# Moving the full-fp32 slices of the low-rank factor stage and the point where the first factor is finished

A Trainium2 kernel in raw Bass, reviewed for correctness before it was run.

## The reference

~~~python
import numpy as np
import jax
import jax.numpy as jnp
def _softmax(x, axis=-1):
    return jax.nn.softmax(x, axis=axis)
def _gelu(x):
    return jax.nn.gelu(x, approximate=True)
def _silu(x):
    return jax.nn.silu(x)
def _sigmoid(x):
    return jax.nn.sigmoid(x)
def _layernorm(x, axis=-1, eps=1e-05):
    m = jnp.mean(x, axis=axis, keepdims=True)
    v = jnp.var(x, axis=axis, keepdims=True)
    return (x - m) / jnp.sqrt(v + eps)
def _scatter_add(tgt, idx, src, axis=0):
    return tgt.at[idx].add(src)
def _segment_sum(src, seg, n):
    return jax.ops.segment_sum(src, seg, n)
kernel_name = 'mk_adaln_ffn_d1_seqx_r2_b68b1d'
def setup_inputs(seed: int=0):
    np.random.seed(seed)
    _w = jnp.asarray
    def _rec_inputs():
        import jax
        import jax.numpy as jnp
        _rk = jax.random.key(seed)
        x = -0.0002928 + 1 * jax.random.normal(jax.random.fold_in(_rk, 1), (8, 1024, 512), jnp.float32)
        _lenS = 1024 - jax.random.randint(jax.random.fold_in(_rk, 7), (8,), 0, max(1, 1024 // 4) + 1, jnp.int32)
        _lenS2 = 1024 - jax.random.randint(jax.random.fold_in(_rk, 8), (8,), 0, max(1, 1024 // 4) + 1, jnp.int32)
        cond_1024 = -0.00356592 + 0.997978 * jax.random.normal(jax.random.fold_in(_rk, 11), (8, 512), jnp.float32)
        return (x, cond_1024)
    x, cond_1024 = _rec_inputs()
    def _L0_cond_setup():
        import jax, jax.numpy as jnp
        import numpy as np
        B, T, D = (128, 32, 512)
        ADA, INTER, RANK = (512, 512, 8)
        LN_EPS = 1e-05
        def _layernorm(x, g, b):
            mu = jnp.mean(x, axis=-1, keepdims=True)
            var = jnp.var(x, axis=-1, keepdims=True)
            return (x - mu) * jax.lax.rsqrt(var + LN_EPS) * g + b
        key = jax.random.key(seed)
        ks = jax.random.split(key, 9)
        return {'x': jax.random.normal(ks[0], (B, T, D), dtype=jnp.float32), 'ada_emb': jax.random.normal(ks[1], (B, ADA), dtype=jnp.float32), 'base_layer': jax.random.normal(ks[2], (D, D), dtype=jnp.float32), 'w1': jax.random.normal(ks[3], (ADA, INTER), dtype=jnp.float32) * 0.02, 'b1': jnp.zeros((INTER,), dtype=jnp.float32), 'w2': jax.random.normal(ks[4], (INTER, 2 * D * RANK), dtype=jnp.float32) * 0.02, 'b2': jnp.zeros((2 * D * RANK,), dtype=jnp.float32), 'ln_g': jnp.ones((ADA,), dtype=jnp.float32), 'ln_b': jnp.zeros((ADA,), dtype=jnp.float32)}
    _L0_cond_all = _L0_cond_setup()
    _L0_cond_in = {k: v for k, v in _L0_cond_all.items() if k in ('base_layer', 'w1', 'b1', 'w2', 'b2', 'ln_g', 'ln_b')}
    del _L0_cond_all
    def _L0_ffn_setup():
        import jax, jax.numpy as jnp
        import numpy as np
        FP8_MAX = 448.0
        def quant_fp8(x):
            amax = jnp.max(jnp.abs(x)).astype(jnp.float32)
            scale = jnp.minimum(FP8_MAX / jnp.maximum(amax, 1e-12), FP8_MAX)
            x_fp8 = jnp.clip(x * scale, -FP8_MAX, FP8_MAX).astype(jnp.float8_e4m3fn)
            return (x_fp8, 1.0 / scale)
        key = jax.random.key(seed)
        k1, k2, k3 = jax.random.split(key, 3)
        B, S, IN, OUT = (4, 4096, 512, 512)
        input = jax.random.normal(k1, (B, S, IN), dtype=jnp.float32)
        bound = 1.0 / np.sqrt(IN)
        weight = jax.random.uniform(k2, (OUT, IN), dtype=jnp.float32, minval=-bound, maxval=bound)
        bias = jax.random.uniform(k3, (OUT,), dtype=jnp.float32, minval=-bound, maxval=bound)
        return {'input': input, 'weight': weight, 'bias': bias}
    _L0_ffn_all = _L0_ffn_setup()
    _L0_ffn_in = {k: v for k, v in _L0_ffn_all.items() if k in ('weight', 'bias')}
    del _L0_ffn_all
    return {'x': x, 'cond_1024': cond_1024, 'L0_cond_base_layer': _L0_cond_in['base_layer'], 'L0_cond_w1': _L0_cond_in['w1'], 'L0_cond_b1': _L0_cond_in['b1'], 'L0_cond_w2': _L0_cond_in['w2'], 'L0_cond_b2': _L0_cond_in['b2'], 'L0_cond_ln_g': _L0_cond_in['ln_g'], 'L0_cond_ln_b': _L0_cond_in['ln_b'], 'L0_ffn_weight': _L0_ffn_in['weight'], 'L0_ffn_bias': _L0_ffn_in['bias']}
def reference(x, cond_1024, L0_cond_base_layer, L0_cond_w1, L0_cond_b1, L0_cond_w2, L0_cond_b2, L0_cond_ln_g, L0_cond_ln_b, L0_ffn_weight, L0_ffn_bias):
    import jax
    import jax.numpy as jnp
    def _L0_cond_ref(x, ada_emb, base_layer, w1, b1, w2, b2, ln_g, ln_b):
        import jax, jax.numpy as jnp
        import numpy as np
        B, T, D = (128, 32, 512)
        ADA, INTER, RANK = (512, 512, 8)
        LN_EPS = 1e-05
        def _layernorm(x, g, b):
            mu = jnp.mean(x, axis=-1, keepdims=True)
            var = jnp.var(x, axis=-1, keepdims=True)
            return (x - mu) * jax.lax.rsqrt(var + LN_EPS) * g + b
        b, t, d = x.shape
        ae = _layernorm(ada_emb, ln_g, ln_b)
        h = jax.nn.gelu(ae @ w1 + b1, approximate=False)
        xw = h @ w2 + b2
        x_a, x_b = jnp.split(xw, 2, axis=-1)
        x_a = x_a.reshape(b, d, RANK)
        x_b = x_b.reshape(b, d, RANK)
        layer = base_layer[None, :, :] + jnp.einsum('bdr,bkr->bdk', x_a, x_b)
        out = jnp.einsum('btc,bco->bto', x, layer)
        return x + out
    def _L0_ffn_ref(input, weight, bias):
        import jax, jax.numpy as jnp
        import numpy as np
        FP8_MAX = 448.0
        def quant_fp8(x):
            amax = jnp.max(jnp.abs(x)).astype(jnp.float32)
            scale = jnp.minimum(FP8_MAX / jnp.maximum(amax, 1e-12), FP8_MAX)
            x_fp8 = jnp.clip(x * scale, -FP8_MAX, FP8_MAX).astype(jnp.float8_e4m3fn)
            return (x_fp8, 1.0 / scale)
        prev_shape = input.shape
        x2d = input.reshape(-1, weight.shape[1])
        w_fp8, w_scale = quant_fp8(weight)
        x_fp8, x_scale = quant_fp8(x2d)
        acc = jnp.matmul(x_fp8.astype(jnp.float32), w_fp8.astype(jnp.float32).T)
        out2d = (acc * (x_scale * w_scale) + bias).astype(jnp.bfloat16)
        out = out2d.reshape(*prev_shape[:-1], weight.shape[0]).astype(input.dtype)
        return out
    x = x + _L0_ffn_ref(_L0_cond_ref(x, cond_1024, L0_cond_base_layer, L0_cond_w1, L0_cond_b1, L0_cond_w2, L0_cond_b2, L0_cond_ln_g, L0_cond_ln_b), L0_ffn_weight, L0_ffn_bias)
    return x
_drawn_inputs = setup_inputs
def setup_inputs(seed=0):
    import zlib
    import numpy as np
    out = dict(_drawn_inputs(seed))
    spreads = {'L0_cond_b1': (0.0, 0.1),
     'L0_cond_b2': (0.0, 0.1),
     'L0_cond_ln_g': (1.0, 0.2),
     'L0_cond_ln_b': (0.0, 0.385)}
    factors = {'L0_ffn_bias': 29.165}
    for name, (base, spread) in spreads.items():
        noise = np.random.default_rng([zlib.crc32(name.encode()), seed]).standard_normal(out[name].shape)
        drawn = base * np.exp(spread * noise) if base else spread * noise
        out[name] = jnp.asarray(drawn.astype(out[name].dtype))
    for name, factor in factors.items():
        out[name] = (out[name] * factor).astype(out[name].dtype)
    return out
~~~

## The kernel before

This version passed the check below.

~~~python
import concourse.bass as bass
from concourse import mybir
from contextlib import ExitStack
B, T, D = 8, 1024, 512
RANK = 8
P = 128
KC = D // P
N = 512
HALVES = T // N
CHUNK = KC * N
SIDES = 2
SLICES = SIDES * RANK
WHOLE = [2, 5]
SPLIT = [n for n in range(SLICES) if n not in WHOLE]
BR = B * RANK
QUAD = 32
PER_STACK = QUAD // RANK
STACKS = B // PER_STACK
LN_EPS = 1e-5
FP8_MAX = 448.0
HALF_STEP = 8.0
KEEP_MASK = -16
TO_SMALLEST_STEP = 1.5 * 2.0 ** (23 - 9)
def adaln_ffn(nc, x, cond, base, w1, b1, w2, b2, ln_g, ln_b, w, bias, out):
    f32, f32r, bf16, i16 = mybir.dt.float32, mybir.dt.float32r, mybir.dt.bfloat16, mybir.dt.int16
    ALU, ACT, AX = mybir.AluOpType, mybir.ActivationFunctionType, mybir.AxisListType
    LAST = B - 1
    ctx = ExitStack()
    with ctx:
        def sb(name, shape, dt, scope=ctx):
            return scope.enter_context(nc.sbuf_tensor(name, shape, dt))
        def sem(name):
            return ctx.enter_context(nc.semaphore(name))
        y = sb("y", [P, B, KC, T], f32)
        w_q = sb("w_q", [P, KC, D], bf16)
        ident = sb("ident", [P, P], f32)
        ones_row = sb("ones_row", [1, P], f32)
        rank_mask = sb("rank_mask", [P, B], f32)
        b1_col = sb("b1_col", [P, KC], f32)
        g_col = sb("g_col", [P, KC], f32)
        lb_col = sb("lb_col", [P, KC], f32)
        bias_col = sb("bias_col", [P, KC], f32)
        tile_max = sb("tile_max", [P, 2 * B * HALVES], f32)
        part_max = sb("part_max", [P, 1], f32)
        w_part_max = sb("w_part_max", [P, 1], f32)
        w_max = sb("w_max", [P, 1], f32)
        all_max = sb("all_max", [1, 1], f32)
        sc = sb("sc", [P, 10], f32)
        w_scale, w_unscale, y_scale, unscale = (sc[:, n:n + 1] for n in (2, 3, 6, 8))
        w1_sb = y[:, LAST, 0:2, :].rearrange("p a (k n) -> p (a k) n", n=D)
        cond_sb = y[0:B, LAST, 2, 0:D]
        early = ExitStack()
        with early:
            h_spread = sb("h_spread", [P, KC, RANK, P], f32r, early)
            b2_sb = sb("b2_sb", [RANK, SIDES, D], f32, early)
            spread_b2 = sb("spread_b2", [RANK, B, RANK], f32, early)
            spread_rows = sb("spread_rows", [P, STACKS, P // QUAD, QUAD], f32, early)
            ae = sb("ae", [B, D], f32, early)
            bands = sb("bands", [P, P // QUAD, STACKS, PER_STACK], f32, early)
            h_whole = sb("h_whole", [P, KC, len(WHOLE), BR], f32, early)
            ln_stats = sb("ln_stats", [B, nc.vector.BN_STATS_DIM], f32, early)
            ln_mv = sb("ln_mv", [B, nc.vector.BN_AGGR_DIM], f32, early)
            ln_s = sb("ln_s", [B, 3], f32, early)
            ae_t = sb("ae_t", [P, KC, B], f32, early)
            h_t = sb("h_t", [P, KC, B], f32, early)
            h_hi = sb("h_hi", [P, KC, B], f32r, early)
        mid = ExitStack()
        with mid:
            layer_hi = sb("layer_hi", [P, KC, D], f32r, mid)
            layer_lo = sb("layer_lo", [P, KC, D], f32r, mid)
            layer_sum = [sb(f"layer_sum{g}", [P, KC, D // 2], f32, mid) for g in range(2)]
            products = layer_sum[0][:, :, :].rearrange("p (s a) n -> p s (a n)", s=SIDES)
            base_sb = sb("base_sb", [P, KC, D], f32, mid)
            a_stack = sb("a_stack", [P, STACKS, D], f32r, mid)
            b_stack = sb("b_stack", [P, STACKS, D], f32r, mid)
            a_own = sb("a_own", [P, D], f32r, mid)
            part_hi, part_lo = zip(*[[sb(f"part_{which}{n}", [P, KC, N], f32r, mid) for which in ("hi", "lo")]
                                     for n in range(2)])
        late = ExitStack()
        with late:
            scaled = sb("scaled", [P, 2, T], f32, late)
            ffn = [scaled[:, j // 2, T // 2 * (j % 2):T // 2 * (j % 2 + 1)].bitcast(bf16) for j in range(KC)]
            pattern = sb("pattern", [P, 2, 2 * T], i16, late)
            resid_a = sb("resid_a", [P, 3, 2, T], f32, late)
            head = sb("head", [P, N], f32, late)
            resid_b = sb("resid_b", [P, 2, 2, T], f32, late)
            y_q = [sb(f"y_q{n}", [P, KC, T], bf16, late) for n in range(2)]
        ps = ctx.enter_context(nc.psum_tensor("ps", [P, 8, N], f32))
        ps_t, ps_h = ps[:, 0, :], ps[:, 1, :]
        PRODUCT_BANK = 4
        FACTOR_BANK = (6, 2)
        ps_bcast, ps_row = ps[:, 4, 0:1], ps[0:1, 4, P:2 * P]
        cond_in = sem("cond_in")
        small_in = sem("small_in")
        w1_in = sem("w1_in")
        b2_in = sem("b2_in")
        base_in = sem("base_in")
        w_in = sem("w_in")
        w2_in = [sem(f"w2_in{n}") for n in range(4)]
        x_in = [sem(f"x_in{n}") for n in range(2)]
        x0_in = sem("x0_in")
        resid_in = [sem(f"resid_in{n}") for n in range(2)]
        consts = sem("consts")
        spread_steps = sem("spread_steps")
        own = sem("own")
        ln_var = sem("ln_var")
        ln_std = sem("ln_std")
        ae_ready = sem("ae_ready")
        ae_moved = sem("ae_moved")
        ae_t_ready = sem("ae_t_ready")
        h_sum = sem("h_sum")
        h_ready = sem("h_ready")
        spread_ready = sem("spread_ready")
        w2_hi = sem("w2_hi")
        w2_lo = sem("w2_lo")
        w2_used = sem("w2_used")
        product_kept = sem("product_kept")
        factor_mm = sem("factor_mm")
        stack_hi = sem("stack_hi")
        stack_lo = sem("stack_lo")
        spread_zero = sem("spread_zero")
        head_kept = sem("head_kept")
        base_ready = sem("base_ready")
        own_ready = sem("own_ready")
        layer_mm = sem("layer_mm")
        layer_summed = sem("layer_summed")
        layer_hi_ready = sem("layer_hi_ready")
        layer_lo_ready = sem("layer_lo_ready")
        x_hi = sem("x_hi")
        x_lo = sem("x_lo")
        y_mm = sem("y_mm")
        y_kept = sem("y_kept")
        y_maxed = sem("y_maxed")
        wait_carrier = sem("wait_carrier")
        w_part_ready = sem("w_part_ready")
        w_max_ready = sem("w_max_ready")
        w_scale_ready = sem("w_scale_ready")
        w_scaled = sem("w_scaled")
        w_steps = sem("w_steps")
        w_q_ready = sem("w_q_ready")
        max_steps = sem("max_steps")
        part_max_ready = sem("part_max_ready")
        max_row = sem("max_row")
        all_max_ready = sem("all_max_ready")
        max_bcast = sem("max_bcast")
        scale_ready = sem("scale_ready")
        unscale_ready = sem("unscale_ready")
        y_scaled = sem("y_scaled")
        q_rounded = sem("q_rounded")
        q_cut = sem("q_cut")
        q_ready = sem("q_ready")
        ffn_mm = sem("ffn_mm")
        ffn_ready = sem("ffn_ready")
        added = sem("added")
        stored = sem("stored")
        def high_half(ap):
            return ap.bitcast(i16).rearrange("p k (n two) -> p k n two", two=2)[:, :, :, 1]
        def w2_slice(n):
            return y[:, n // 2, 2 * (n % 2):2 * (n % 2) + 2, :].rearrange("p a (k n) -> p (a k) n", n=N)
        def w2_half(n, j):
            return w2_slice(n)[:, 2 * j:2 * j + 2, :]
        w_stage = y[:, LAST, 0:2, :]
        w_pattern = y[:, LAST, 2:3, :].rearrange("p a n -> p (a n)").bitcast(i16).rearrange("p (k n) -> p k n", k=2)
        def resid(t, h):
            if isinstance(t, int) and t == 0:
                return y[:, LAST, 2 * h:2 * h + 2, :]
            if isinstance(t, int) and 2 * t + h < 7:
                half = 2 * t + h - 2
                return resid_a[:, half, :, :] if half < 3 else resid_b[:, half - 3, :, :]
            return y[:, t - 3, 0:2, :] if h else y[:, t - 4, 2:4, :]
        A_DONE = 8
        block = ctx.enter_context(nc.Block())
        @block.sync
        def _(sp):
            sp.dma_start(cond_sb, cond).then_inc(cond_in, 16)
            sp.dma_start(w1_sb, w1).then_inc(w1_in, 16)
            for dst, src in ((g_col[:, :], ln_g), (lb_col[:, :], ln_b),
                             (b1_col[:, :], b1), (bias_col[:, :], bias)):
                sp.dma_start(dst, src).then_inc(small_in, 16)
            sp.dma_start(b2_sb[:, :, :], b2).then_inc(b2_in, 16)
            for n in range(4):
                sp.dma_start(w2_slice(n), w2[n]).then_inc(w2_in[n], 16)
            for n in range(4, SLICES):
                sp.wait_ge(w2_in[n % 4], 16 * (n // 4))
                if n == SLICES - 2:
                    sp.wait_ge(spread_ready, 1)
                sp.dma_start(w2_slice(n), w2[n]).then_inc(w2_in[n % 4], 16)
            sp.wait_ge(w2_used, 4)
            sp.dma_start(y[:, 0, :, 0:N], x[0, :, :, 0:N]).then_inc(x_in[0], 16)
            sp.wait_ge(w2_used, 2 * WHOLE[-1] + 2)
            sp.dma_start(base_sb[:, :, :], base).then_inc(base_in, 16)
            sp.dma_start(y[:, 0, :, N:T], x[0, :, :, N:T]).then_inc(x0_in, 16)
            def load_x(b, par, before):
                sp.wait_ge(w2_used, 4 * b + 4)
                if before is not None:
                    sp.wait_ge(x_in[par], before)
                sp.dma_start(y[:, b, :, :], x[b]).then_inc(x_in[par], 16)
            load_x(1, 1, None)
            sp.wait_ge(w2_used, 2 * SLICES)
            sp.dma_start(w_stage, w).then_inc(w_in, 16)
            for b in range(2, B):
                if b == LAST:
                    sp.wait_ge(w_q_ready, 1)
                load_x(b, b % 2, 16 * (b // 2))
            sp.wait_ge(layer_hi_ready, 2 * B)
            sp.wait_ge(layer_lo_ready, 2 * B)
            def load_resid(t, h):
                sp.dma_start(resid(t, h), x[t - 1, :, 2 * h:2 * h + 2, :]).then_inc(resid_in[t % 2], 16)
            load_resid(1, 0)
            load_resid(1, 1)
            load_resid(2, 0)
            sp.wait_ge(y_mm, 4 * LAST + 2)
            load_resid(2, 1)
            sp.wait_ge(resid_in[1], 32)
            load_resid(3, 0)
            for t in range(B):
                if t + 3 < B:
                    sp.wait_ge(q_rounded, KC * (t + 1) + 2)
                    load_resid(t + 3, 1)
                if t + 4 < B:
                    sp.wait_ge(q_rounded, KC * (t + 1) + 4)
                    sp.wait_ge(resid_in[t % 2], 16 * (t + 2 + t % 2))
                    load_resid(t + 4, 0)
                for h in range(2):
                    if t < B - 1:
                        sp.wait_ge(added, 4 * t + 2 * h + 2)
                        sp.dma_start(out[t - 1 if t else LAST, :, 2 * h:2 * h + 2, :], resid(t, h)).then_inc(stored, 16)
            for j in range(KC):
                sp.wait_ge(added, 4 * LAST + j + 1)
                sp.dma_start(out[LAST - 1, :, j, :], resid(LAST, j // 2)[:, j % 2, :]).then_inc(stored, 16)
            sp.wait_ge(stored, 16 * (2 * (B - 1) + KC))
        @block.gpsimd
        def _(pool):
            pool.memset(ident[:, :], 0.0).then_inc(consts, 1)
            pool.memset(ones_row[:, :], 1.0).then_inc(consts, 1)
            pool.memset(bands[:, :, :, :], 1.0).then_inc(consts, 1)
            pool.memset(spread_b2[:, :, :], 0.0).then_inc(spread_steps, 1)
            pool.memset(spread_rows[:, :, :, :], 0.0).then_inc(spread_steps, 1)
            pool.wait_ge(consts, 3)
            pool.affine_select(out=ident[:, :], in_=ident[:, :], compare_op=ALU.not_equal, fill=1.0, base=0,
                               pattern=[[-1, P]], channel_multiplier=1).then_inc(consts, 1)
            pool.memset(h_spread[:, :, :, :].bitcast(f32), 0.0).then_inc(spread_zero, 1)
            pool.memset(h_whole[:, :, :, :], 0.0).then_inc(spread_zero, 1)
            pool.affine_select(out=bands[:, :, :, :], in_=bands[:, :, :, :], compare_op=ALU.is_ge, fill=0.0,
                               base=0, pattern=[[-QUAD, P // QUAD], [0, STACKS], [-RANK, PER_STACK]],
                               channel_multiplier=1).then_inc(consts, 1)
            pool.wait_ge(consts, 5)
            pool.affine_select(out=bands[:, :, :, :], in_=bands[:, :, :, :], compare_op=ALU.is_ge, fill=0.0,
                               base=RANK - 1, pattern=[[QUAD, P // QUAD], [0, STACKS], [RANK, PER_STACK]],
                               channel_multiplier=-1).then_inc(consts, 1)
            pool.wait_ge(spread_steps, 2)
            pool.affine_select(out=spread_b2[:, :, :], in_=spread_b2[:, :, :], compare_op=ALU.not_equal, fill=1.0,
                               base=0, pattern=[[0, B], [-1, RANK]], channel_multiplier=1)\
                .then_inc(spread_steps, 1)
            for part in range(2):
                pool.wait_ge(spread_steps, 3 + part)
                pool.affine_select(out=spread_rows[:, :, :, :], in_=spread_rows[:, :, :, :],
                                   compare_op=ALU.not_equal, fill=1.0, base=-BR * part,
                                   pattern=[[-QUAD, STACKS], [0, P // QUAD], [-1, QUAD]], channel_multiplier=1)\
                    .then_inc(spread_steps, 1)
            pool.wait_ge(w_part_ready, 1)
            pool.partition_all_reduce(w_max[:, :], w_part_max[:, :], P, bass.bass_isa.ReduceOp.max)\
                .then_inc(w_max_ready, 1)
        @block.scalar
        def _(act):
            act.wait_ge(ln_var, 1)
            act.activation(ln_s[:, 1:2], ln_s[:, 0:1], ACT.Sqrt).then_inc(ln_std, 1)
            def split_w2(i):
                n = SPLIT[i]
                act.wait_ge(w2_in[n % 4], 16 * (n // 4 + 1))
                for j in range(2):
                    if i >= 2:
                        act.wait_ge(w2_used, 2 * SPLIT[i - 2] + j + 1)
                    act.activation(part_hi[i % 2][:, 2 * j:2 * j + 2, :], w2_half(n, j), ACT.Copy).then_inc(w2_hi, 1)
            for i in range(2):
                split_w2(i)
            for m in range(KC):
                act.wait_ge(h_sum, KC)
                act.activation(h_t[:, m, :], ps_h[:, B * m:B * (m + 1)], ACT.Gelu,
                               bias=b1_col[:, m:m + 1]).then_inc(h_ready, 1)
            def keep_product(s):
                act.wait_ge(w2_used, 2 * RANK * (s + 1))
                act.activation(products[:, s, :], ps[:, PRODUCT_BANK + s, :], ACT.Copy).then_inc(product_kept, 1)
            def split_x(b, h, par):
                if isinstance(b, int) and b == 0:
                    act.wait_ge(w2_used, 2 * (SLICES - 1 + h))
                else:
                    act.wait_ge(y_mm, 4 * b + 2 * h - 2)
                if isinstance(b, int) and b == 0 and h == 1:
                    act.wait_ge(x0_in, 16)
                else:
                    act.wait_ge(x_in[par], 16 * ((b + 2 - par) // 2) if isinstance(b, int) else 8 * (b - par) + 16)
                act.activation(part_hi[h][:, :, :], y[:, b, :, N * h:N * (h + 1)], ACT.Copy).then_inc(x_hi, 1)
            def keep_y(b, h, g, first_bank, waited=False):
                if not waited:
                    act.wait_ge(y_mm, 4 * b + 2 * h + g + 1)
                    if not isinstance(b, int):
                        act.sem_inc(wait_carrier, 1)
                bank = first_bank + 2 * g
                act.activation(y[:, b, 2 * g:2 * g + 2, N * h:N * (h + 1)], ps[:, bank:bank + 2, :],
                               ACT.Copy).then_inc(y_kept, 1)
            def split_layer(b, g):
                act.wait_ge(layer_summed, 2 * b + g + 1)
                if not (isinstance(b, int) and b == 0):
                    act.wait_ge(y_mm, 4 * b - 1 + g)
                act.activation(layer_hi[:, :, D // 2 * g:D // 2 * (g + 1)], layer_sum[g][:, :, :],
                               ACT.Copy).then_inc(layer_hi_ready, 1)
            def batch(b, par):
                split_x(b, 1, par)
                keep_y(b, 0, 0, 4 * par)
                split_x(b + 1, 0, 1 - par)
                keep_y(b, 0, 1, 4 * par, waited=True)
                for g in range(2):
                    split_layer(b + 1, g)
                    keep_y(b, 1, g, 4 * par, waited=True)
            for i in range(2, A_DONE):
                split_w2(i)
            keep_product(0)
            split_w2(A_DONE)
            act.wait_ge(factor_mm, STACKS)
            act.activation(a_stack[:, :, :], ps[:, FACTOR_BANK[0]:FACTOR_BANK[0] + STACKS, :], ACT.Copy)\
                .then_inc(stack_hi, 1)
            for i in range(A_DONE + 1, len(SPLIT)):
                split_w2(i)
            split_x(0, 0, 0)
            keep_product(1)
            for s in range(STACKS):
                act.wait_ge(factor_mm, STACKS + s + 1)
                act.activation(b_stack[:, s, :], ps[:, FACTOR_BANK[1] + s, :], ACT.Copy).then_inc(stack_hi, 1)
            for g in range(2):
                split_layer(0, g)
            batch(0, 0)
            act.wait_ge(w_scale_ready, 1)
            act.activation(w_stage, w_stage, ACT.Copy, scale=w_scale).then_inc(w_scaled, 1)
            with act.Fori(0, (B - 2) // 2) as i:
                batch(2 * i + 1, 1)
                batch(2 * i + 2, 0)
            split_x(LAST, 1, 1)
            act.wait_ge(y_maxed, 4 * LAST + 1)
            act.activation(head[:, :], ps[:, 4, :], ACT.Copy).then_inc(head_kept, 1)
            def scale_y(t, h):
                act.activation(y[:, t - 1, 2 * h:2 * h + 2, :], y[:, t - 1, 2 * h:2 * h + 2, :], ACT.Copy,
                               scale=y_scale).then_inc(y_scaled, 1)
            def finish_ffn(t, j):
                act.wait_ge(ffn_mm, (1, 3, 3, 4)[j] if isinstance(t, int) and t == 0 else 4 * t + j + 1)
                if not (isinstance(t, int) and t == 0):
                    act.wait_ge(added, 4 * t + j - 3)
                act.activation(ffn[j], ps[:, 2 * j:2 * j + 2, :].rearrange("p a n -> p (a n)"), ACT.Identity,
                               bias=bias_col[:, j:j + 1], scale=unscale).then_inc(ffn_ready, 1)
            def second(t, last=False):
                if isinstance(t, int) and t == 0:
                    for j in range(KC):
                        finish_ffn(t, j)
                    for h in range(2):
                        scale_y(t + 2, h)
                    return
                for h in range(2):
                    finish_ffn(t, 2 * h)
                    finish_ffn(t, 2 * h + 1)
                    if not last:
                        scale_y(t + 2, h)
            act.wait_ge(scale_ready, 1)
            act.wait_ge(head_kept, 1)
            act.wait_ge(y_kept, 4 * LAST)
            for c in range(KC):
                if c >= 2:
                    act.wait_ge(q_rounded, c - 1)
                act.activation(scaled[:, c % 2, 0:N], head[:, :] if c == 0 else ps[:, 4 + c, :], ACT.Copy,
                               scale=y_scale).then_inc(y_scaled, 1)
                act.activation(scaled[:, c % 2, N:T], ps[:, c, :], ACT.Copy, scale=y_scale).then_inc(y_scaled, 1)
            for h in range(2):
                scale_y(1, h)
            act.wait_ge(unscale_ready, 1)
            second(0)
            with act.Fori(1, B - 2) as t:
                second(t)
            second(B - 2, last=True)
            second(LAST, last=True)
        @block.vector
        def _(dve):
            count = [0]
            def then(instruction):
                count[0] += 1
                instruction.then_inc(own, 1)
                dve.wait_ge(own, count[0])
            dve.wait_ge(cond_in, 16)
            then(dve.bn_stats(out=ln_stats[:, :], in_=cond_sb))
            then(dve.bn_aggr(out=ln_mv[:, :], in_=ln_stats[:, :]))
            dve.tensor_scalar(ln_s[:, 0:1], ln_mv[:, 1:2], LN_EPS, None, ALU.add).then_inc(ln_var, 1)
            dve.wait_ge(ln_std, 1)
            then(dve.reciprocal(ln_s[:, 2:3], ln_s[:, 1:2]))
            dve.tensor_scalar(ae[:, :], cond_sb, ln_mv[:, 0:1], ln_s[:, 2:3], ALU.subtract, ALU.mult)\
                .then_inc(ae_ready, 1)
            dve.wait_ge(small_in, 16 * 4)
            for k in range(KC):
                dve.wait_ge(ae_moved, KC)
                dve.tensor_scalar(ae_t[:, k, :], ps_t[:, B * k:B * (k + 1)], g_col[:, k:k + 1], lb_col[:, k:k + 1],
                                  ALU.mult, ALU.add).then_inc(ae_t_ready, 1)
            def split_w2(i, j):
                dve.wait_ge(w2_hi, 2 * i + j + 1)
                dve.tensor_tensor(part_lo[i % 2][:, 2 * j:2 * j + 2, :], w2_half(SPLIT[i], j),
                                  part_hi[i % 2][:, 2 * j:2 * j + 2, :].bitcast(f32), ALU.subtract).then_inc(w2_lo, 1)
            split_w2(0, 0)
            split_w2(0, 1)
            split_w2(1, 0)
            dve.wait_ge(h_ready, KC)
            then(dve.tensor_copy(h_hi[:, :, :], h_t[:, :, :]))
            dve.wait_ge(spread_zero, 2)
            for r in range(RANK):
                dve.tensor_copy(h_spread[:, :, r, r:BR:RANK], h_hi[:, :, :].bitcast(f32))
                last = dve.tensor_tensor(h_spread[:, :, r, BR + r:P:RANK], h_t[:, :, :], h_hi[:, :, :].bitcast(f32),
                                         ALU.subtract)
            for i, n in enumerate(WHOLE):
                last = dve.tensor_copy(h_whole[:, :, i, n % RANK:BR:RANK], h_t[:, :, :])
            last.then_inc(spread_ready, 1)
            dve.wait_ge(consts, 6)
            dve.tensor_reduce(rank_mask[:, :], bands[:, :, :, :].rearrange("p q s n -> p (s n) q"), AX.X, ALU.add)\
                .then_inc(own, 1)
            count[0] += 1
            def stack_low(stack, s, bank, first, rows):
                at = stack[first:first + rows, s, :]
                return dve.tensor_tensor(at, ps[first:first + rows, bank, :], at.bitcast(f32), ALU.subtract)
            def own_rows(b):
                stack = a_stack[:, b // PER_STACK, :] if isinstance(b, int) else \
                    a_stack[:, bass.ds(b // PER_STACK, 1), :].rearrange("p a n -> p (a n)")
                dve.tensor_scalar(a_own[:, :], stack.bitcast(f32), rank_mask[:, b:b + 1] if isinstance(b, int)
                                  else rank_mask[:, bass.ds(b, 1)], None, ALU.mult).then_inc(own_ready, 1)
            def split_x(b, h):
                dve.wait_ge(x_hi, 2 * b + h + 1)
                dve.tensor_tensor(part_lo[h][:, :, :], y[:, b, :, N * h:N * (h + 1)],
                                  part_hi[h][:, :, :].bitcast(f32), ALU.subtract).then_inc(x_lo, 1)
            def sum_layer(b, first_bank):
                for g in range(2):
                    dve.wait_ge(layer_mm, 2 * b + g + 1)
                    if not (isinstance(b, int) and b == 0):
                        dve.wait_ge(layer_hi_ready, 2 * b + g - 1)
                    bank = first_bank + 2 * g
                    dve.tensor_tensor(layer_sum[g][:, :, :], ps[:, bank:bank + 2, :].rearrange("p a (c n) -> p (a c) n", c=2),
                                      base_sb[:, :, D // 2 * g:D // 2 * (g + 1)],
                                      ALU.add).then_inc(layer_summed, 1)
            def split_layer(b, g):
                dve.wait_ge(layer_hi_ready, 2 * b + g + 1)
                dve.tensor_tensor(layer_lo[:, :, D // 2 * g:D // 2 * (g + 1)], layer_sum[g][:, :, :],
                                  layer_hi[:, :, D // 2 * g:D // 2 * (g + 1)].bitcast(f32), ALU.subtract)\
                    .then_inc(layer_lo_ready, 1)
            def max_y(b, h, g):
                if isinstance(b, int) and b == LAST:
                    dve.wait_ge(y_mm, 4 * b + 2 * h + g + 1)
                    bank = 4 * (1 - h) + 2 * g
                    src = ps[:, bank:bank + 2, :]
                else:
                    dve.wait_ge(y_kept, 4 * b + 2 * h + g + 1)
                    src = y[:, b, 2 * g:2 * g + 2, N * h:N * (h + 1)]
                at = 4 * b + 2 * h + g
                dve.tensor_reduce(tile_max[:, at:at + 1] if isinstance(b, int) else tile_max[:, bass.ds(at, 1)],
                                  src, AX.XY, ALU.max,
                                  apply_absolute_value=True).then_inc(y_maxed, 1)
            step = [0]
            def w_then(instruction):
                step[0] += 1
                instruction.then_inc(w_steps, 1)
                dve.wait_ge(w_steps, step[0])
            def weight_scale():
                dve.wait_ge(w_in, 16)
                dve.tensor_reduce(w_part_max[:, :], w_stage, AX.XY, ALU.max, apply_absolute_value=True)\
                    .then_inc(w_part_ready, 1)
                dve.wait_ge(w_max_ready, 1)
                w_then(dve.tensor_scalar(sc[:, 0:1], w_max[:, :], 1e-12, None, ALU.max))
                w_then(dve.reciprocal(sc[:, 1:2], sc[:, 0:1]))
                dve.tensor_scalar(w_scale, sc[:, 1:2], FP8_MAX, FP8_MAX, ALU.mult, ALU.min).then_inc(w_scale_ready, 1)
                dve.wait_ge(w_scale_ready, 1)
                dve.reciprocal(w_unscale, w_scale).then_inc(w_steps, 1)
                step[0] += 1
            def batch(b, par, last=False):
                if not last:
                    own_rows(b + 1)
                split_x(b, 1)
                if isinstance(b, int) and b == 0:
                    weight_scale()
                for g in range(2):
                    max_y(b, 0, g)
                if not last:
                    sum_layer(b + 1, 4 * (1 - par))
                    split_x(b + 1, 0)
                for g in range(2):
                    if not last:
                        split_layer(b + 1, g)
                    max_y(b, 1, g)
            split_w2(1, 1)
            for i in range(2, A_DONE + 1):
                for j in range(2):
                    split_w2(i, j)
            dve.wait_ge(stack_hi, 1)
            for q in (1, 3):
                last = stack_low(a_stack, slice(0, STACKS), slice(FACTOR_BANK[0], FACTOR_BANK[0] + STACKS), QUAD * q, QUAD)
            then(last)
            own_rows(0)
            for i in range(A_DONE + 1, len(SPLIT)):
                for j in range(2):
                    split_w2(i, j)
            dve.wait_ge(base_in, 16)
            for k in range(KC):
                last = dve.tensor_tensor(base_sb[:, k, P * k:P * (k + 1)], base_sb[:, k, P * k:P * (k + 1)],
                                         ident[:, :], ALU.add)
            last.then_inc(base_ready, 1)
            split_x(0, 0)
            for s in range(STACKS):
                dve.wait_ge(stack_hi, 1 + s + 1)
                stack_low(b_stack, s, FACTOR_BANK[1] + s, 2 * QUAD, 2 * QUAD).then_inc(stack_lo, 1)
            dve.wait_ge(base_ready, 1)
            sum_layer(0, 4)
            for g in range(2):
                split_layer(0, g)
            batch(0, 0)
            dve.wait_ge(w_scaled, 1)
            w_then(dve.tensor_scalar(w_pattern, high_half(w_stage), HALF_STEP, None, ALU.add))
            w_then(dve.tensor_scalar(w_pattern, w_pattern, KEEP_MASK, None, ALU.bitwise_and))
            dve.tensor_scalar(w_q[:, :, :].rearrange("p (a k) n -> p a (k n)", a=2), w_pattern.bitcast(bf16),
                              TO_SMALLEST_STEP, TO_SMALLEST_STEP, ALU.add, ALU.subtract).then_inc(w_q_ready, 1)
            with dve.Fori(0, (B - 2) // 2) as i:
                batch(2 * i + 1, 1)
                batch(2 * i + 2, 0)
            batch(LAST, LAST % 2, last=True)
            dve.wait_ge(y_maxed, 4 * B)
            dve.tensor_reduce(part_max[:, :], tile_max[:, :], AX.X, ALU.max).then_inc(part_max_ready, 1)
            dve.wait_ge(max_row, 1)
            dve.tensor_reduce(all_max[:, :], ps_row, AX.X, ALU.max).then_inc(all_max_ready, 1)
            dve.wait_ge(max_bcast, 1)
            dve.tensor_scalar(sc[:, 4:5], ps_bcast, 1e-12, None, ALU.max).then_inc(max_steps, 1)
            dve.wait_ge(max_steps, 1)
            dve.reciprocal(sc[:, 5:6], sc[:, 4:5]).then_inc(max_steps, 1)
            dve.wait_ge(max_steps, 2)
            dve.tensor_scalar(y_scale, sc[:, 5:6], FP8_MAX, FP8_MAX, ALU.mult, ALU.min).then_inc(scale_ready, 1)
            dve.wait_ge(scale_ready, 1)
            dve.reciprocal(sc[:, 7:8], y_scale).then_inc(max_steps, 1)
            dve.wait_ge(max_steps, 3)
            dve.tensor_scalar(unscale, sc[:, 7:8], w_unscale, None, ALU.mult).then_inc(unscale_ready, 1)
            def round_up(t, h):
                dve.wait_ge(q_ready, KC * t - KC + 2 * h + 2)
                dve.wait_ge(y_scaled, 2 * KC + 2 * (t - 1) + h + 1)
                dve.tensor_scalar(pattern[:, h, :].rearrange("p (k n) -> p k n", k=2),
                                  high_half(y[:, t - 1, 2 * h:2 * h + 2, :]), HALF_STEP, None,
                                  ALU.add).then_inc(q_rounded, 2)
            def cut(t, h):
                dve.wait_ge(q_rounded, KC * t + 2 * h + 2)
                dve.tensor_scalar(pattern[:, h, :], pattern[:, h, :], KEEP_MASK, None, ALU.bitwise_and)\
                    .then_inc(q_cut, 2)
            def small_steps(t, h, par):
                dve.wait_ge(q_cut, KC * t + 2 * h + 2)
                if h == 0 and not (isinstance(t, int) and t < 2):
                    dve.wait_ge(ffn_mm, 4 * t - 4)
                dve.tensor_scalar(y_q[par][:, 2 * h:2 * h + 2, :].rearrange("p k n -> p (k n)"),
                                  pattern[:, h, :].bitcast(bf16), TO_SMALLEST_STEP, TO_SMALLEST_STEP,
                                  ALU.add, ALU.subtract).then_inc(q_ready, 2)
            def add_x(t, j, par):
                if j == 0 and not (isinstance(t, int) and t == 0):
                    dve.wait_ge(resid_in[par], 16 * (t + par))
                dve.wait_ge(ffn_ready, 4 * t + j + 1)
                at = resid(t, j // 2)[:, j % 2, :]
                dve.tensor_tensor(at, at, ffn[j], ALU.add).then_inc(added, 1)
            def second(t, par, last=False):
                if not last:
                    for step_of in (round_up, cut):
                        for h in range(2):
                            step_of(t + 1, h)
                    for h in range(2):
                        small_steps(t + 1, h, 1 - par)
                for j in range(KC):
                    add_x(t, j, par)
            def piece(c):
                return pattern[:, c // 2, T * (c % 2):T * (c % 2 + 1)]
            def round_up_chunk(c):
                dve.wait_ge(y_scaled, 2 * c + 2)
                dve.tensor_scalar(piece(c).rearrange("p (a n) -> p a n", a=1),
                                  high_half(scaled[:, c % 2:c % 2 + 1, :]), HALF_STEP, None, ALU.add)\
                    .then_inc(q_rounded, 1)
            def cut_chunk(c):
                dve.wait_ge(q_rounded, c + 1)
                dve.tensor_scalar(piece(c), piece(c), KEEP_MASK, None, ALU.bitwise_and).then_inc(q_cut, 1)
            def small_steps_chunk(c):
                dve.wait_ge(q_cut, c + 1)
                dve.tensor_scalar(y_q[0][:, c, :], piece(c).bitcast(bf16), TO_SMALLEST_STEP, TO_SMALLEST_STEP,
                                  ALU.add, ALU.subtract).then_inc(q_ready, 1)
            round_up_chunk(0)
            cut_chunk(0)
            for c in range(1, KC):
                round_up_chunk(c)
                small_steps_chunk(c - 1)
                cut_chunk(c)
            small_steps_chunk(KC - 1)
            second(0, 0)
            second(1, 1)
            second(2, 0)
            second(3, 1)
            with dve.Fori(0, (B - 6) // 2) as i:
                second(2 * i + 4, 0)
                second(2 * i + 5, 1)
            second(6, 0)
            second(LAST, LAST % 2, last=True)
        @block.tensor
        def _(pe):
            pe.wait_ge(consts, 6)
            pe.wait_ge(ae_ready, 1)
            for k in range(KC):
                pe.matmul(ps_t[:, B * k:B * (k + 1)], ae[:, P * k:P * (k + 1)], ident[0:B, 0:B],
                          start=True, stop=True).then_inc(ae_moved, 1)
            pe.wait_ge(w1_in, 16)
            pe.wait_ge(ae_t_ready, KC)
            for m in range(KC):
                for k in range(KC):
                    last = pe.matmul(ps_h[:, B * m:B * (m + 1)], y[:, LAST, k // 2, D * (k % 2) + P * m:D * (k % 2) + P * (m + 1)], ae_t[:, k, :],
                                     start=(k == 0), stop=(k == KC - 1))
                last.then_inc(h_sum, 1)
            def finish_factors(side):
                pe.wait_ge(product_kept, side + 1)
                for s in range(STACKS):
                    pe.matmul(ps[:, FACTOR_BANK[side] + s, :], spread_rows[:, s, :, :].rearrange("p a n -> p (a n)"),
                              products[:, side, :], start=True, stop=True).then_inc(factor_mm, 1)
            pe.wait_ge(spread_ready, 1)
            for n in range(SLICES):
                side, r = n // RANK, n % RANK
                if n in WHOLE:
                    pe.wait_ge(w2_in[n % 4], 16 * (n // 4 + 1))
                for j in range(2):
                    if n in WHOLE:
                        for k in range(2 * j, 2 * j + 2):
                            last = pe.matmul(ps[0:BR, PRODUCT_BANK + side, :], h_whole[:, k, WHOLE.index(n), :],
                                             w2_slice(n)[:, k, :], start=False, stop=False)
                    else:
                        i = SPLIT.index(n)
                        pe.wait_ge(w2_lo, 2 * i + j + 1)
                        for k in range(2 * j, 2 * j + 2):
                            for part in (part_hi, part_lo):
                                last = pe.matmul(ps[:, PRODUCT_BANK + side, :], h_spread[:, k, r, :],
                                                 part[i % 2][:, k, :],
                                                 start=(r == 0 and k == 0 and part is part_hi),
                                                 stop=(r == RANK - 1 and k == KC - 1 and part is part_lo))
                    last.then_inc(w2_used, 1)
                if r == 1:
                    pe.wait_ge(b2_in, 16)
                    pe.wait_ge(spread_steps, 5)
                    pe.matmul(ps[0:BR, PRODUCT_BANK + side, :], spread_b2[:, :, :].rearrange("p a n -> p (a n)"),
                              b2_sb[:, side, :], start=False, stop=False)
                if n == SPLIT[A_DONE - 1]:
                    finish_factors(0)
            finish_factors(1)
            def layer(b, first_bank):
                stack = b_stack[:, b // PER_STACK, :] if isinstance(b, int) else \
                    b_stack[:, bass.ds(b // PER_STACK, 1), :].rearrange("p a n -> p (a n)")
                pe.wait_ge(own_ready, b + 1)
                for g in range(2):
                    if not (isinstance(b, int) and b < 2):
                        pe.wait_ge(y_kept, 4 * b - 5 + g)
                    cols = slice(D // 2 * g, D // 2 * (g + 1))
                    for c in range(KC):
                        at = ps[:, first_bank + 2 * g + c // 2, D // 2 * (c % 2):D // 2 * (c % 2 + 1)]
                        last = pe.matmul(at, a_own[:, P * c:P * (c + 1)], stack[:, cols], start=True, stop=True)
                    last.then_inc(layer_mm, 1)
            def x_layer(b, h, first_bank, last_tile=False):
                pe.wait_ge(x_lo, 2 * b + h + 1)
                for g in range(2):
                    if h == 0:
                        pe.wait_ge(layer_lo_ready, 2 * b + g + 1)
                    else:
                        pe.wait_ge(y_kept, 4 * b - 2 + g + 1 if last_tile else 4 * b + g + 1)
                    for m in range(2):
                        c = 2 * g + m
                        for k in range(KC):
                            w_hi = layer_hi[:, k, P * c:P * (c + 1)]
                            w_lo = layer_lo[:, k, P * c:P * (c + 1)]
                            for w_part, x_part in ((w_hi, part_hi), (w_hi, part_lo), (w_lo, part_hi)):
                                last = pe.matmul(ps[:, first_bank + c, :], w_part, x_part[h][:, k, :],
                                                 start=(k == 0 and w_part is w_hi and x_part is part_hi),
                                                 stop=(k == KC - 1 and w_part is w_lo))
                    last.then_inc(y_mm, 1)
            def batch(b, par, last=False):
                x_layer(b, 0, 4 * par)
                if not last:
                    layer(b + 1, 4 * (1 - par))
                x_layer(b, 1, 4 * (1 - par if last else par), last_tile=last)
            pe.wait_ge(stack_lo, 1)
            layer(0, 4)
            pe.wait_ge(stack_lo, STACKS)
            batch(0, 0)
            with pe.Fori(0, (B - 2) // 2) as i:
                batch(2 * i + 1, 1)
                batch(2 * i + 2, 0)
            batch(LAST, LAST % 2, last=True)
            pe.wait_ge(part_max_ready, 1)
            pe.wait_ge(head_kept, 1)
            pe.matmul(ps_row, part_max[:, :], ident[:, :], start=True, stop=True).then_inc(max_row, 1)
            pe.wait_ge(all_max_ready, 1)
            pe.matmul(ps_bcast, ones_row[:, :], all_max[:, :], start=True, stop=True).then_inc(max_bcast, 1)
            def add_chunk(par, j, k):
                for h in range(HALVES):
                    last = pe.matmul(ps[:, 2 * j + h, :], w_q[:, k, P * j:P * (j + 1)],
                                     y_q[par][:, k, N * h:N * (h + 1)], start=(k == 0), stop=(k == KC - 1))
                if k == KC - 1:
                    last.then_inc(ffn_mm, 1)
            def second(t, par):
                pe.wait_ge(q_ready, KC * t + KC)
                for j in range(KC):
                    pe.wait_ge(ffn_ready, 4 * t + j - 3)
                    for k in range(KC):
                        add_chunk(par, j, k)
            pe.wait_ge(w_q_ready, 1)
            pe.wait_ge(y_scaled, 4)
            for k in range(KC):
                pe.wait_ge(q_ready, k + 1)
                for j in (0, 2):
                    add_chunk(0, j, k)
            pe.wait_ge(y_scaled, 2 * KC)
            for j in (1, 3):
                for k in range(KC):
                    add_chunk(0, j, k)
            with pe.Fori(0, (B - 2) // 2) as i:
                second(2 * i + 1, 1)
                second(2 * i + 2, 0)
            second(LAST, LAST % 2)
def kernel(x, cond_1024, L0_cond_base_layer, L0_cond_w1, L0_cond_b1, L0_cond_w2, L0_cond_b2, L0_cond_ln_g,
           L0_cond_ln_b, L0_ffn_weight, L0_ffn_bias):
    import numpy as np
    import concourse.bacc as bacc
    from concourse.bass_utils import run_bass_kernel_spmd
    def rows(a):
        a = np.asarray(a)
        return a.reshape(KC, P, -1).transpose(1, 0, 2)
    def column(a):
        return np.asarray(a).reshape(KC, P).T
    w2 = np.asarray(L0_cond_w2)
    b2 = np.asarray(L0_cond_b2)
    arrays = {
        "x": np.asarray(x).reshape(B, T, KC, P).transpose(0, 3, 2, 1),
        "cond": np.asarray(cond_1024),
        "base": rows(L0_cond_base_layer),
        "w1": rows(L0_cond_w1),
        "b1": column(L0_cond_b1),
        "w2": w2.reshape(KC, P, SIDES, D, RANK).transpose(2, 4, 1, 0, 3).reshape(SLICES, P, KC, D),
        "b2": b2.reshape(SIDES, D, RANK).transpose(2, 0, 1),
        "ln_g": column(L0_cond_ln_g),
        "ln_b": column(L0_cond_ln_b),
        "w": rows(np.asarray(L0_ffn_weight).T),
        "bias": column(L0_ffn_bias),
    }
    arrays = {f"in_{k}": np.ascontiguousarray(v) for k, v in arrays.items()}
    nc = bacc.Bacc("TRN2", target_bir_lowering=False, num_devices=1)
    args = [nc.dram_tensor(k, v.shape, mybir.dt.from_np(v.dtype), kind="ExternalInput").ap()
            for k, v in arrays.items()]
    out = nc.dram_tensor("out", (B, P, KC, T), mybir.dt.float32, kind="ExternalOutput").ap()
    adaln_ffn(nc, *args, out)
    got = run_bass_kernel_spmd(nc, [arrays], core_ids=[0]).results[0]["out"]
    return np.ascontiguousarray(got.transpose(0, 3, 2, 1).reshape(B, T, D))
~~~

## The change

The rank-8 factors come from sixteen `w2` slices. Two of them go through a plain fp32 matmul with `h_whole`; the other fourteen are split into high and low f32r parts by ScalarE and VectorE. The change makes slices 5 and 9 the plain ones, one per side, so that TensorE gets work needing no split in both halves of the stage. `A_DONE` moves to 9, so the first side's factors are finished after slice 10 and the split pipeline stays ahead of TensorE.

~~~diff
--- before.py
+++ after.py
@@ -9,9 +9,9 @@
 HALVES = T // N
 CHUNK = KC * N
 SIDES = 2
 SLICES = SIDES * RANK
-WHOLE = [2, 5]
+WHOLE = [5, 9]
 SPLIT = [n for n in range(SLICES) if n not in WHOLE]
 BR = B * RANK
 QUAD = 32
 PER_STACK = QUAD // RANK
@@ -167,9 +167,9 @@
             if isinstance(t, int) and 2 * t + h < 7:
                 half = 2 * t + h - 2
                 return resid_a[:, half, :, :] if half < 3 else resid_b[:, half - 3, :, :]
             return y[:, t - 3, 0:2, :] if h else y[:, t - 4, 2:4, :]
-        A_DONE = 8
+        A_DONE = 9
         block = ctx.enter_context(nc.Block())
         @block.sync
         def _(sp):
             sp.dma_start(cond_sb, cond).then_inc(cond_in, 16)
~~~

## The check

The check is the build for the chip, then a run in the instruction-level simulator with its race detector on. The run must end, and the outputs must be finite and agree with the reference within bounds. The ways it can end:

A. it passes
B. a data race: two accesses to the same memory (SBUF, PSUM or DRAM) that nothing orders, a PSUM bank conflict among them
C. a semaphore race: a wait that different increments can meet, or an increment or clear that is not ordered with a wait and can change what the wait sees
D. deadlock or hang: instructions wait on each other for ever, whether the build finds the cycle, the simulator stops, or the run times out
E. NaN or inf turns up in an output or on the way
F. wrong values: finite, but they differ from the reference by more than the check allows
G. a read of memory that was never written or still holds another tile's data, or an access out of bounds
H. the build refuses the kernel: no space, an operand or instruction that the hardware rules do not allow, or a check of the builder such as low-precision accumulation
I. the chip stops the program with an error

## The review, before the run

**Derived values.** `SPLIT` becomes [0,1,2,3,4,6,7,8,10,11,12,13,14,15], still 14 entries. `SPLIT[A_DONE - 1]` is `SPLIT[8]` = 10. `h_whole` keeps its shape, so no SBUF address moves.

**Aliased SBUF (most at risk).** `early` and `mid` tensors share addresses. By the declared sizes, `h_whole` sits at bytes 23936 to 25984 of the region. `layer_sum[1]` covers 20480 to 24576 and `base_sb` covers 24576 to 32768.
- `h_whole` now stays live until slice 9. The `base_sb` load waits on `sp.wait_ge(w2_used, 2 * WHOLE[-1] + 2)`, now 20, which is slice 9's second half. The wait follows the constant.
- `layer_sum[1]` is first written after `layer_mm`, behind every slice in TensorE order.
- `products` is `layer_sum[0]`, bytes 16384 to 20480, exactly over `b2_sb`. `keep_product(0)` writes only the first 2048 bytes, which is side 0 of `b2_sb`. That side was read after slice 1, and the wait is `w2_used` ≥ 16. Side 1 is read after slice 9 and overwritten only at `w2_used` ≥ 32.
- `a_stack` starts at 32768, past the end of `early` (about 26500).

**PSUM accumulation.** `start=True` needs r == 0 to be a split slice, and 0 and 8 are. `stop` needs 7 and 15, also split. Slice 9 (r = 1) adds with `start=False` to partitions 0:64 of bank 5, after slice 8 started all 128 partitions. The side-1 `b2` matmul follows it in TensorE order.

**`h_whole` layout.** The writer uses `n % RANK:BR:RANK` with index i, giving r = 5 and r = 1. The reader uses `WHOLE.index(n)`, so they match. `h_spread` is filled for all eight r, so side-0 slices 1 and 2 and side-1 slices 10 and 13 have their split weights.

**DMA waits.** Slice 9 waits for `w2_in[1]` ≥ 48. The loads of 1, 5, 9 and 13 are serialised by `sp.wait_ge(w2_in[n % 4], 16 * (n // 4))`, so load 13 cannot supply that count. The x load over slices 8 and 9 waits for `w2_used` ≥ 20, and the one over slices 2 and 3 waits for 8.

**Split buffers.** `part_hi[i % 2]` is rewritten after `2 * SPLIT[i - 2] + j + 1`. For i = 8 that is 15 and 16 (slice 7). For i = 9 it is 17 and 18 (slice 8). For i = 10 it is 21 and 22 (slice 10). VectorE's `part_lo` inherits this order through `w2_hi`. Slices 14 and 15 keep indices 12 and 13, so `split_x(0, h)` still meets the right buffer at 30 and 32.

**Deadlock around `A_DONE`, the place that deserves the least trust.**
- ScalarE runs splits 2 to 8, then `keep_product(0)` (needs slice 7), then split 9 (needs slice 8), then waits for `factor_mm` ≥ 2.
- TensorE runs through slice 10, which needs `w2_lo` ≥ 18 (i = 8), then waits for `product_kept` ≥ 1. ScalarE supplies that without needing anything past slice 7.
- VectorE runs splits up to i = 9 before `stack_hi`, so TensorE has i = 8 before the factors and i = 9 for slice 11.
- No cycle exists. The later base load cannot block either: all w2 loads precede it in the queue, and VectorE asks for `base_in` only after its last split.

**Banks.** `keep_product(0)` reads bank 4 while TensorE writes bank 5. The side-0 factors use banks 6 and 7, and `layer(0, 4)` reuses them only after `own_ready`, which follows both readers. The side-1 factors use banks 2 and 3, guarded by `stack_lo`.

**Numerics.** Each slice is still computed either in fp32 or with all four split products. Only which rows take which path changes.

A 94%, B 2%, C 0.5%, D 1.5%, E 0.3%, F 1%, G 0.3%, H 0.3%, I 0.1%.

Forecast: A

## The result

The version passed the check.

## An earlier try

An earlier version of this change failed with a data race:

~~~text
RaceCondition: Single-core race (core 0)
WRITE(part_hi0) without proper synchronization with prior op READ(part_hi0) which is DVE instruction #60, but this WRITE is only synchronized with DVE instructions through #59.
Prior Instruction I-688 : DVE TensorTensor wait:S[w2_hi]>=29 out=[dt.float32r@part_lo0_set:[[2048, 128], [1, 1024]]] in=[dt.float32@y_set+30720:[[32768, 128], [1, 1024]], dt.float32@part_hi0_set:[[2048, 128], [1, 1024]]] op=AluOpType.subtract  update:S[w2_lo]++1
Current Instruction I-303 : ACT Activation wait:S[x_in0]>=16 out=[dt.float32r@part_hi0_set:[[2048, 128], [1, 2048]]] in=[dt.float32@y_set:[[32768, 128], [1024, 4], [1, 512]], 0, 1, 0] func=ActivationFunctionType.Copy  update:S[x_hi]++1
~~~

From that version to this one:

~~~diff
--- before.py
+++ after.py
@@ -10,7 +10,7 @@
 CHUNK = KC * N
 SIDES = 2
 SLICES = SIDES * RANK
-WHOLE = [5]
+WHOLE = [5, 9]
 SPLIT = [n for n in range(SLICES) if n not in WHOLE]
 BR = B * RANK
 QUAD = 32
~~~

## Which parts matter

Each of these was run through the same check:

- the change without its part at lines 13 to 13 (from `WHOLE = [2, 5]`) of the kernel before: passed the check
- the change without its part at lines 171 to 171 (from `A_DONE = 8`) of the kernel before: passed the check

## Why

**The riskiest place is the hand-over of the split buffers to `x`, and the earlier try decides it.** `split_x(0, h, 0)` rewrites `part_hi[h]` after `act.wait_ge(w2_used, 2 * (SLICES - 1 + h))`, which is 30 for h = 0 and 32 for h = 1.

- The value 30 means that TensorE has finished slices 0 to 14. It frees `part_hi[0]` only if slice 15 sits in buffer 1.
- The buffer is `i % 2`, where i is the position in `SPLIT`, so the number of split slices must be even.
- With `WHOLE = [5]` there are 15. Slice 15 gets i = 14, buffer 0, and its two VectorE subtractions wait for `w2_hi` ≥ 29 and 30.
- The message shows this: the subtraction with `S[w2_hi]>=29` reads `part_hi0`, and ScalarE's copy for `x` overwrites it. A wait for 30 says nothing about slice 15.
- With `[5, 9]` there are 14. Slice 14 is i = 12 (buffer 0) and slice 15 is i = 13 (buffer 1), so 30 and 32 are the right counts. That edit alone separates the failing version from the passing one.

**`h_whole` under `base_sb`.** The declared sizes put `h_whole` at bytes 23936 to 25984 of the shared region and `base_sb` at 24576 to 32768. `h_whole` is now read up to slice 9. The load waits for `sp.wait_ge(w2_used, 2 * WHOLE[-1] + 2)`, now 20, which is slice 9's second half. A literal 12, right for `[2, 5]`, would let the DMA write, after slice 5, over `h_whole` values that slice 9 still needs (not run).

**Start and stop.** The expressions `start=(r == 0 and k == 0 and part is part_hi)` and `stop=(r == RANK - 1 ...` exist only in the split branch. Slices 0 and 8 must therefore be split to give each bank its start, and slices 7 and 15 carry the stop flag; all four are split. Moving slice 8 instead of 9 would leave bank 5 without its start (not run). Slice 9's plain matmul and the side-1 `b2` matmul use `start=False` and follow slice 8 in TensorE order.

**`A_DONE`.** TensorE calls `finish_factors(0)` after slice `SPLIT[A_DONE - 1]`, now slice 10, and waits there for `product_kept`.
- ScalarE first runs splits up to i = 8, which is slice 10. It then runs `keep_product(0)`, which needs `w2_used` ≥ 16, that is slice 7. Both are reached before TensorE's wait, so no cycle forms.
- VectorE runs splits to i = 9 before it waits for `stack_hi`. ScalarE raises that after its own split 9 and the two factor matmuls.
- The value has room to move. `[5, 9]` with 8 (slice 8) passed, and `[2, 5]` with 9 (slice 10) passed. A value of 6 would put TensorE's wait after slice 6, before the slice 7 that `keep_product(0)` needs, and would hang (not run).

**Loads.** Slice 9 waits for `w2_in[1]` ≥ 48. Slice 13's load on the same semaphore is issued only after `sp.wait_ge(w2_in[n % 4], 16 * (n // 4))` has seen 48, so it cannot supply that count.

**Not settled.** The two runs with one part left out show that neither edit depends on the other. They do not show how far either constant can move. No timing is shown, so nothing says whether the new placement helps.

## On a chip

Nothing shown is a chip run, so the order established by the semaphores rests on the code and the race detector. The skill's PSUM page says that a collision needs the same bank and quadrant; by the code, ScalarE reads bank 4 in `keep_product(0)` while TensorE writes bank 5, which fits that rule. The values from the fp32 and f32r paths on silicon, and any gain in speed, are left open.

## The review in hindsight

The forecast was right. The step that mattered most is one sentence in the split-buffer paragraph: "Slices 14 and 15 keep indices 12 and 13, so `split_x(0, h)` still meets the right buffer at 30 and 32." That is the condition the earlier try broke, when an odd number of split slices put slice 15 into buffer 0.

The ranking was less good. The review gave least trust to the deadlock around `A_DONE`, yet both values of that constant passed when one part was left out. The fixed counts 30 and 32, which silently require an even `len(SPLIT)`, were closed in a single line and not named as the fragile spot. Saying what an odd count would do would have shown how little protects that place.

The base-load argument held: the addresses were worked out, and the wait was seen to follow `WHOLE[-1]`.

## What to carry to other kernels

When a list of work items is re-partitioned and the remaining items rotate through two buffers, check which buffer the last items land in. A later user that waits on a fixed count may depend on the parity of the list's length, as the failing one-entry version shows. Then check which waits follow the list, as `2 * WHOLE[-1] + 2` does, and which are fixed, as `2 * (SLICES - 1 + h)` is.
